# A change to a kernel

A Trainium2 kernel in raw Bass. Each change is traced through the code before it is run; then its result is given, and at the end why.

## The inputs

From the reference program:

~~~python
kernel_name = 'mk_adj_preln_d1_adj_r2_a1190a'
_drawn_inputs = setup_inputs
def setup_inputs(seed: int=0):
    np.random.seed(seed)
    _w = jnp.asarray
    def _rec_inputs():
        import jax
        import jax.numpy as jnp
        _gk = jax.random.key(seed)
        x = -0.0005207 + 1.001 * jax.random.normal(jax.random.fold_in(_gk, 1), (4096, 128), jnp.float32)
        _a = jax.random.bernoulli(jax.random.fold_in(_gk, 2), 0.00195312, (4096, 4096))
        _a = jnp.logical_or(_a, jnp.eye(4096, dtype=bool))
        _af = _a.astype(jnp.float32)
        _af = _af * jax.random.uniform(jax.random.fold_in(_gk, 3), (4096, 4096), jnp.float32, 0.05, 1)
        adj = _af
        return (x, adj)
    x, adj = _rec_inputs()
    def _L0_gnn_setup():
        import jax, jax.numpy as jnp
        import numpy as np
        D_IN = 128
        D_ATTN = 64
        STEPS = 2
        TOP_P = 0.9
        TAU = 1.0
        LN_EPS = 1e-05
        N_NODES = 4096
        def _top_p_attention(X, W1, W2, W3):
            q = X @ W1.T @ W2.T
            k = X @ W3.T
            logits = q @ k.T / TAU
            probs = jax.nn.softmax(logits, axis=-1)
            idx = jnp.argsort(-probs, axis=-1)
            sp = jnp.take_along_axis(probs, idx, axis=-1)
            cs = jnp.cumsum(sp, axis=-1)
            keep_sorted = cs - sp < TOP_P
            rows = jnp.arange(probs.shape[0])[:, None]
            mask = jnp.zeros(probs.shape, dtype=bool).at[rows, idx].set(keep_sorted)
            A = probs * mask
            return A / jnp.maximum(A.sum(-1, keepdims=True), 1e-12)
        key = jax.random.key(seed)
        ks = jax.random.split(key, 8)
        N, d, da, steps = (N_NODES, D_IN, D_ATTN, STEPS)
        X = jax.random.normal(ks[0], (N, d), dtype=jnp.float32)
        S = jax.random.uniform(ks[1], (N, N), dtype=jnp.float32)
        W1 = jax.random.normal(ks[2], (da, d), dtype=jnp.float32) / np.sqrt(d)
        W2 = jax.random.normal(ks[3], (da, da), dtype=jnp.float32) / np.sqrt(da)
        W3 = jax.random.normal(ks[4], (da, d), dtype=jnp.float32) / np.sqrt(d)
        U1 = jax.random.normal(ks[5], (steps, d, d), dtype=jnp.float32) / np.sqrt(d)
        U2 = jax.random.normal(ks[6], (steps, d, d), dtype=jnp.float32) / np.sqrt(d)
        ln_g = jnp.ones((d,), dtype=jnp.float32)
        ln_b = jnp.zeros((d,), dtype=jnp.float32)
        return {'X': X, 'S': S, 'W1': W1, 'W2': W2, 'W3': W3, 'U1': U1, 'U2': U2, 'ln_g': ln_g, 'ln_b': ln_b}
    _L0_gnn_all = _L0_gnn_setup()
    _L0_gnn_in = {k: v for k, v in _L0_gnn_all.items() if k in ('W1', 'W2', 'W3', 'U1', 'U2', 'ln_g', 'ln_b')}
    del _L0_gnn_all
    return {'x': x, 'adj': adj, 'L0_gnn_W1': _L0_gnn_in['W1'], 'L0_gnn_W2': _L0_gnn_in['W2'], 'L0_gnn_W3': _L0_gnn_in['W3'], 'L0_gnn_U1': _L0_gnn_in['U1'], 'L0_gnn_U2': _L0_gnn_in['U2'], 'L0_gnn_ln_g': _L0_gnn_in['ln_g'], 'L0_gnn_ln_b': _L0_gnn_in['ln_b']}
def setup_inputs(seed=0):
    import zlib
    import numpy as np
    out = dict(_drawn_inputs(seed))
    spreads = {'L0_gnn_ln_g': (1.0, 0.2), 'L0_gnn_ln_b': (0.0, 0.1)}
    factors = {}
    for name, (base, spread) in spreads.items():
        noise = np.random.default_rng([zlib.crc32(name.encode()), seed]).standard_normal(out[name].shape)
        drawn = base * np.exp(spread * noise) if base else spread * noise
        out[name] = jnp.asarray(drawn.astype(out[name].dtype))
    for name, factor in factors.items():
        out[name] = (out[name] * factor).astype(out[name].dtype)
    return out
~~~

## The kernel

This version passes the check below. Parts that the changes do not touch are left out, as marked.

~~~python
import math
from contextlib import ExitStack
import concourse.bass as bass
from concourse import mybir
F32 = mybir.dt.float32
BF16 = mybir.dt.bfloat16
I32 = mybir.dt.int32
U8 = mybir.dt.uint8
ALU = mybir.AluOpType
ACT = mybir.ActivationFunctionType
AX = mybir.AxisListType
P = 128
STEPS = 2
TOP_P = 0.9
LN_EPS = 1e-5
BANK = 512
BISECTIONS = 42
ROUND = 4e-6
GUESSES = (2, 3)
PASSES = (2, 3)
FIT = (((1036.006, 31.52957, 187.3382, 12.39108, -1976.677), (0.2168218, 2.57589, 0.1679492, -29.09772),
        (0.3511833, 0.5193884, -165.1593), (0.03148887, -11.18061), (936.4665,)),
       ((3064.828, 84.69452, 56.84225, 20.79385, -5429.973), (0.5793702, 1.001703, 0.2991108, -74.41246),
        (0.3296734, -3.690579, -51.25389), (-0.006668411, -16.91651), (2407.304,)))
ROOT = 1.0 / 64
AHEAD = 13.0
AHEAD_AGAIN = 14.0
SHRINK = 80.0
FEW = 30.0
LOWEST = -60.0
PIECES = 16
ROUNDS = 5
def program(nc, x, adj, adj_t, w1, w2_t, w3_t, u1_t, u2_t, ln_g, ln_b, eye, out):
    N, D = x.shape
    DA = w1.shape[0]
    NT = N // P
    LN2 = math.log(2.0)
    LOG_SCALE, LOG_SHIFT = LN2 * 2.0 ** -23, (0.043 - 127) * LN2
    LOG_NODES = math.log(N / math.sqrt(2 * math.pi))
    PAIRS = NT // 2
    CHUNK = 2 * BANK
    BUFS = 4
    NC = N // CHUNK
    NB = N // BANK
    JC = 4
    AB = 4
    AC = NT // JC
    FILLS = NT * NB + 2 * PAIRS
    xa_dram = nc.dram_tensor("xa_next", [N, D], F32, kind="Internal").ap()
    xf_dram = nc.dram_tensor("xf_next", [N, D], F32, kind="Internal").ap()
    z_dram = nc.dram_tensor("z_sum", [N, D], F32, kind="Internal").ap()
    def tiled(ap):
        return ap.rearrange("(t p) d -> p t d", p=P)
    with ExitStack() as ctx:
        def sb(name, shape, dt=F32):
            return ctx.enter_context(nc.sbuf_tensor(name, shape, dt))
        def sem(name):
            return ctx.enter_context(nc.semaphore(name))
        ps_logits = ctx.enter_context(nc.psum_tensor("ps_logits", [P, 2, CHUNK], F32))
        ps_turn = ctx.enter_context(nc.psum_tensor("ps_turn", [P, 2, BANK], F32))
        ps_att = ctx.enter_context(nc.psum_tensor("ps_att", [P, BANK], F32))
        ps_adj = ctx.enter_context(nc.psum_tensor("ps_adj", [P, BANK], F32))
        xa = sb("xa", [P, NT, D])
        xf = sb("xf", [P, NT, D])
        bufs = sb("bufs", [P, BUFS, N])
        probs_t = sb("probs_t", [P, NT, 2 * P])
        q_ab = sb("q_ab", [P, N], BF16)
        q_ac = sb("q_ac", [P, N], BF16)
        k_ab = sb("k_ab", [P, N], BF16)
        k_ba = sb("k_ba", [P, N], BF16)
        k_ca = sb("k_ca", [P, N], BF16)
        adj_buf = sb("adj_buf", [P, AB, JC, 2 * P])
        att_t = sb("att_t", [P, 2 * P])
        adj_out_t = sb("adj_out_t", [P, 2 * P])
        fin = sb("fin", [P, 2, 2, 2 * D])
        z_base = fin[:, 0, :, D:2 * D]
        z_pair = sb("z_pair", [P, 2, D])
        eye_sb = sb("eye_sb", [P, P])
        root = sb("root", [P, 1])
        wq2 = sb("wq2", [D, 2, DA])
        wk2 = sb("wk2", [D, 2, DA])
        u_eye = sb("u_eye", [D, 2, 2 * D])
        u_last = sb("u_last", [D, 2, D])
        row_inv = sb("row_inv", [P, NT])
        kept_inv = sb("kept_inv", [P, NT])
        kept = sb("kept", [P, NT])
        chunk_max = sb("chunk_max", [P, NC])
        neg_max = sb("neg_max", [P, BUFS])
        stat = sb("stat", [P, 6, NT])
        moment = sb("moment", [P, 3 * NT])
        model = sb("model", [P, 10, NT])
        gram = sb("gram", [P, D])
        gram_half = sb("gram_half", [P, DA])
        key_gram = sb("key_gram", [DA, DA], BF16)
        key_parts = sb("key_parts", [P, NB + 1])
        key_sum = sb("key_sum", [P, 2], BF16)
        ones_half = sb("ones_half", [P, 1], BF16)
        s = sb("s", [P, 12])
# ... lines 99 to 101 left out
        unused = sb("unused", [P, N], U8)
        q_spread = below[0:DA, 0:N // 2].bitcast(BF16)
        w1_sb = below[0:DA, 0:D]
        w2t_sb = below[0:DA, D:D + DA]
        MOST = NT - 2
        z_most = bufs[:, 0, 0:MOST * D].rearrange("p (t d) -> p t d", d=D)
        adj_rows = xf[:].rearrange("p t d -> p (t d)")
        squares = bufs[:, 1, :].rearrange("p (t d) -> p t d", d=D)
        gain = q_ab[:, 0:2 * D].bitcast(F32)
        shift = q_ab[:, 2 * D:4 * D].bitcast(F32)
        small = sb("small", [P, 8 * PIECES])
        window = sb("window", [P, 8 * ROUNDS])
# ... lines 114 to 128 left out
        minus_half = sb("minus_half", [P, 1])
        def build_tile(tile, tiles=2):
            return probs_t[:, tile:tile + tiles, :].rearrange("p a b -> p (a b)")
        x_t = [build_tile(2 * i) for i in range(2)]
        rest = [[build_tile(4 + 4 * i + 2 * w) for w in range(2)] for i in range(2)]
# ... lines 134 to 173 left out
        turn_full = sem("turn_full")
        turn_free = sem("turn_free")
        att_done = sem("att_done")
        att_copied = sem("att_copied")
        adj_done = sem("adj_done")
        adj_copied = sem("adj_copied")
        adj_loaded = [sem(f"adj_loaded{c}") for c in range(AB)]
        adj_used = sem("adj_used")
# ... lines 182 to 199 left out
        norm_parts = ((z_most, MOST, slice(0, MOST)), (z_pair[:], NT - MOST, slice(MOST, NT)))
        block = ctx.enter_context(nc.Block())
        def fill_of_turn(step, t):
            return FILLS * step + NB * t + 2 * max(0, (t - 1) // 2)
        def fill_of_finish(step, p):
            return fill_of_turn(step, min(2 * p + 2, NT - 1)) + NB
# ... lines 206 to 209 left out
        def passes(step, t):
            return PASSES[0] * t if step == 0 else PASSES[0] * NT + PASSES[1] * t
        STORES = 3
        def stored_before(step, p):
            return 16 * (STORES * p if step == 0 else STORES * PAIRS + p)
        @block.sync
        def _(sp):
# ... lines 217 to 226 left out
            def load_adj(step, p, chunks):
                n = AC * (PAIRS * step + p)
                for c in chunks:
                    src = adj_t[c * JC * P:(c + 1) * JC * P, bass.ts(p, 2 * P)].rearrange("(j q) i -> q j i", q=P)
                    if n + c >= AB:
                        sp.wait_ge(adj_used, n - AB + c + 1)
                    sp.dma_start(adj_buf[:, c % AB], src).then_inc(adj_loaded[c % AB], 16)
            def rows(ap, p):
                return tiled(ap)[:, bass.ts(p, 2), :]
            def store(step, p):
                sp.wait_ge(z_ready, PAIRS * step + p + 1)
                sp.dma_start(rows(z_dram, p), z_pair[:]).then_inc(stored, 16)
                if step == 0:
                    sp.dma_start(rows(xa_dram, p), fin[:, 0, :, D:2 * D]).then_inc(stored, 16)
                    sp.dma_start(rows(xf_dram, p), fin[:, 1, :, D:2 * D]).then_inc(stored, 16)
            def load_base(p):
                if p > 0:
                    sp.wait_ge(z_ready, PAIRS + p)
                sp.dma_start(z_base, rows(z_dram, p)).then_inc(z_base_loaded, 16)
# ... lines 246 to 280 left out
        def _(pe):
            pe.wait_ge(loaded_w, 16 * 11)
            for half in range(2):
                mm = pe.matmul(ps_att[:, half * DA:(half + 1) * DA], w1_sb, w2t_sb, start=True, stop=True)
            mm.then_inc(wq_ready, 1)
            def build_qk(step):
                for g in range(NB):
                    n = NB * step + g
                    if step == 0 and g == 0:
                        pe.wait_ge(normed, 1)
                        pe.wait_ge(w_ready, 1)
                    if step == 1 and g == 0:
                        pe.wait_ge(xa_most_loaded, 16)
                        pe.wait_ge(turn_free, FILLS)
                    if step == 1 and g == NB - 1:
                        pe.wait_ge(xa_last_loaded, 16)
                    turn_x(step, g)
                    for j in range(BANK // P):
                        rows = xa[:, 4 * g + j, :]
                        mm = pe.matmul(ps_att[:, 0:D], rows, rows, start=(g == 0 and j == 0),
                                       stop=(g == NB - 1 and j == BANK // P - 1))
                    if g > 0:
                        product(n - 1)
                mm.then_inc(gram_ready, 1)
                product(NB * step + NB - 1)
            def gram_of_keys(step):
                pe.wait_ge(gram_copied, step + 1)
                pe.matmul(ps_adj[:, 0:DA], gram[:], wk2[:, 0, :], start=True, stop=True).then_inc(half_ready, 1)
                pe.wait_ge(half_copied, step + 1)
                pe.matmul(ps_adj[0:DA, DA:2 * DA], wk2[:, 0, :], gram_half[:], start=True, stop=True)\
                    .then_inc(key_gram_ready, 1)
            def moments_of(step):
                pe.wait_ge(key_gram_copied, step + 1)
                for g in range(NB):
                    n = NB * step + g
                    if g >= 2:
                        pe.wait_ge(spread_used, n - 1)
                    pe.matmul((ps_att, ps_adj)[g % 2][0:DA, :], key_gram[:], q_ab[0:DA, g * BANK:(g + 1) * BANK],
                              start=True, stop=True).then_inc(spread_ready, 1)
                pe.wait_ge(key_sum_ready, step + 1)
                for t in range(NT):
                    pe.matmul(ps_turn[:, 0, 2 * t:2 * t + 2], q_ab[:, bass.ts(t, P)], key_sum[:], start=True, stop=True)
                pe.wait_ge(spread_used, NB * (step + 1))
                for t in range(NT):
                    mm = pe.matmul(ps_turn[:, 0, 2 * NT + t:2 * NT + t + 1], q_spread[:, bass.ts(t, P)], ones_half[0:DA, :],
                                   start=True, stop=True)
                mm.then_inc(moments_ready, 1)
            def turn_x(step, g):
                n = NB * step + g
                if n >= 2:
                    pe.wait_ge(xt_copied, n - 1)
                for j in range(BANK // P):
                    mm = pe.transpose(ps_turn[:, g % 2, j * P:(j + 1) * P], xa[:, 4 * g + j, :], eye_sb[:])
                mm.then_inc(xt_ready, 1)
            def product(n):
                pe.wait_ge(xt_copied, n + 1)
                if n >= 2:
                    pe.wait_ge(part1_sub, 2 * (n - 1))
                for w, weight in enumerate((wq2, wk2)):
                    mm = pe.matmul(ps_logits[:, n % 2, w * BANK:(w + 1) * BANK], weight[:].rearrange("p a b -> p (a b)"),
                                   x_t[n % 2], start=True, stop=True)
                mm.then_inc(qk_ready, 1)
            def logits_of(step, t, chunks=range(NC)):
                for c in chunks:
                    n = NC * NT * step + NC * t + c
                    if n >= 2:
                        pe.wait_ge(logits_taken, n - 1)
                    for b in range(2):
                        dst = ps_logits[:, c % 2, b * BANK:(b + 1) * BANK]
                        cols = slice((2 * c + b) * BANK, (2 * c + b + 1) * BANK)
                        for m, (q, k) in enumerate(((q_ab, k_ab), (q_ab, k_ba), (q_ac, k_ca))):
                            mm = pe.matmul(dst, q[:, bass.ts(t, P)], k[:, cols], start=(m == 0), stop=(m == 2))
                    mm.then_inc(logits_ready, 1)
            def turn(step, t):
                base = fill_of_turn(step, t)
                buf = t % BUFS
                pe.wait_ge(masked, NT * step + t + 1)
                for f in range(NB):
                    if base + f >= 2:
                        pe.wait_ge(turn_free, base + f - 1)
                    for j in range(BANK // P):
                        blk = BANK // P * f + j
                        mm = pe.transpose(ps_turn[:, f % 2, j * P:(j + 1) * P], bufs[:, buf, blk * P:(blk + 1) * P],
                                          eye_sb[:])
                    mm.then_inc(turn_full, 1)
            def att_product(step, p, tiles):
                if 0 in tiles:
                    pe.wait_ge(turn_free, fill_of_turn(step, 2 * p + 1) + NB)
                    if PAIRS * step + p > 0:
                        pe.wait_ge(att_copied, PAIRS * step + p)
                for j in tiles:
                    mm = pe.matmul(ps_att[:, 0:2 * P], xa[:, j, :], probs_t[:, j, :], start=(j == 0), stop=(j == NT - 1))
                if NT - 1 in tiles:
                    mm.then_inc(att_done, 1)
            def adj_product(step, p, chunks):
                n = PAIRS * step + p
                xf_in = xa if step == 0 else xf
                for c in chunks:
                    if c == 0 and n > 0:
                        pe.wait_ge(adj_copied, n)
                    pe.wait_ge(adj_loaded[c % AB], (n * (AC // AB) + c // AB + 1) * 16)
                    for j in range(JC):
                        mm = pe.matmul(ps_adj[:, 0:2 * P], xf_in[:, JC * c + j, :], adj_buf[:, c % AB, j, :],
                                       start=(c == 0 and j == 0), stop=False, skip_group_check=True)
                    mm.then_inc(adj_used, 1)
                if AC - 1 not in chunks:
                    return
                for tile in range(2):
                    mm = pe.matmul(ps_adj[:, tile * P:(tile + 1) * P], xf_in[:, 2 * p + tile, :], eye_sb[:], start=False,
                                   stop=(tile == 1), skip_group_check=True)
                mm.then_inc(adj_done, 1)
            def finish(step, p):
                n = PAIRS * step + p
                base = fill_of_finish(step, p)
                width = 2 * D if step == 0 else D
                for b, (src, ready) in enumerate(((att_t, att_copied), (adj_out_t, adj_copied))):
                    pe.wait_ge(ready, n + 1)
                    pe.wait_ge(turn_free, base + b - 1)
                    for tile in range(2):
                        mm = pe.matmul(ps_turn[:, b, tile * 2 * D:tile * 2 * D + width], src[:, tile * P:(tile + 1) * P],
                                       (u_eye if step == 0 else u_last)[:, b, :], start=True, stop=True)
                    mm.then_inc(turn_full, 1)
            for step in range(STEPS):
                build_qk(step)
                gram_of_keys(step)
                pe.wait_ge(qk_split, NB * (step + 1))
                pe.wait_ge(k_ca_placed, NB * (step + 1))
                pe.wait_ge(k_ba_placed, NB * (step + 1))
                logits_of(step, 0)
                moments_of(step)
                logits_of(step, 1)
                logits_of(step, 2)
                pe.wait_ge(moments_copied, step + 1)
                if step == 1:
                    pe.wait_ge(xf_most_loaded, 16)
                    pe.wait_ge(xf_last_loaded, 16)
                for t in range(NT + 1):
                    p, odd = t // 2, t % 2
                    ahead = t + 3 < NT
                    if t > 0:
                        turn(step, t - 1)
                    if ahead:
                        logits_of(step, t + 3, range(0, 2))
                    if odd:
                        adj_product(step, p, range(0, AC // 2))
                    elif p > 0:
                        att_product(step, p - 1, range(0, NT // 2))
                    if ahead:
                        logits_of(step, t + 3, range(2, NC))
                    if odd:
                        adj_product(step, p, range(AC // 2, AC))
                        if p > 0:
                            finish(step, p - 1)
                    elif p > 0:
                        att_product(step, p - 1, range(NT // 2, NT))
                finish(step, PAIRS - 1)
        @block.scalar
        def _(act):
            def load_rows(t):
                if t > 0:
                    act.wait_ge(rows_summed, t)
                act.dma_start(adj_rows, adj[t * P:(t + 1) * P, :]).then_inc(rows_loaded, 16)
            def sum_rows(t):
                act.wait_ge(rows_loaded, 16 * (t + 1))
                act.activation(adj_rows, adj_rows, ACT.Copy, accum_out=row_sum[:, t:t + 1]).then_inc(rows_summed, 1)
            load_rows(0)
            act.wait_ge(squared, 1)
            act.activation(bufs[:, 0, :], xa[:].rearrange("p t d -> p (t d)"), ACT.Square).then_inc(squared, 1)
            act.wait_ge(squared, 3)
            act.activation(stat[:, 3, :], stat[:, 2, :], ACT.Sqrt).then_inc(squared, 1)
            act.wait_ge(wq_ready, 1)
            act.activation(wq2[:].rearrange("p a b -> p (a b)"), ps_att[:, 0:2 * DA], ACT.Copy).then_inc(w_ready, 1)
            def build_qk(step):
                first, end = NB * step, NB * (step + 1)
                lo, hi = slice(0, DA), slice(DA, 2 * DA)
                take_x(first)
                for n in range(first, end):
# ... lines 458 to 465 left out
                    for w in range(2):
                        act.activation(part[i][w][0], ps_logits[:, i, w * BANK:(w + 1) * BANK], ACT.Copy,
                                       accum_out=key_parts[:, n - first:n - first + 1] if w else None)\
                            .then_inc(part1_ready, 1)
# ... lines 470 to 472 left out
                    act.wait_ge(part1_ready, 4 * n + 4)
                    cols = slice((n - first) * BANK, (n - first + 1) * BANK)
                    act.activation(k_ba[lo, cols], part[i][1][1][lo, :], ACT.Copy)
                    act.activation(k_ba[hi, cols], part[i][1][0][hi, :], ACT.Copy).then_inc(k_ba_placed, 1)
            def take_x(n):
                act.wait_ge(xt_ready, n + 1)
                if n >= 2:
                    act.wait_ge(qk_ready, n - 1)
                act.activation(x_t[n % 2], ps_turn[:, n % 2, :], ACT.Copy).then_inc(xt_copied, 1)
            def copy_grams(step):
                act.wait_ge(gram_ready, step + 1)
                act.activation(gram[:], ps_att[:, 0:D], ACT.Copy).then_inc(gram_copied, 1)
                act.wait_ge(half_ready, step + 1)
                act.activation(gram_half[:], ps_adj[:, 0:DA], ACT.Copy).then_inc(half_copied, 1)
                act.wait_ge(key_gram_ready, step + 1)
                act.activation(key_gram[:], ps_adj[0:DA, DA:2 * DA], ACT.Copy).then_inc(key_gram_copied, 1)
            def exp_of(step, t):
                n, buf = NT * step + t, t % BUFS
                act.wait_ge(max_ready, n + 1)
                for half in range(2):
                    cols = slice(half * (N // 2), (half + 1) * (N // 2))
                    act.activation(bufs[:, buf, cols], bufs[:, buf, cols], ACT.Exp, bias=neg_max[:, buf:buf + 1],
                                   accum_out=half_mass[:, buf, half:half + 1]).then_inc(exp_ready, 1)
            def evaluate(step, t):
                n, buf = NT * step + t, t % BUFS
                before = passes(step, t)
                act.wait_ge(guess_ready, guess_count[step, t, 0])
                act.activation(point[:, buf, 0:1], expo[:, buf, 0:1], ACT.Exp).then_inc(point_ready, 1)
                act.wait_ge(point_ready, n + 1)
                act.wait_ge(exp_ready, 2 * n + 2)
                act.wait_ge(eval_ready, before)
                act.activation(unused[:], bufs[:, buf, :], ACT.Relu, scale=-1.0, bias=point[:, buf, 0:1],
                               accum_out=raw[:, buf, 0:1]).then_inc(eval_ready, 1)
                act.wait_ge(density_ready, n + 1)
                act.activation(point[:, buf, 1:3], expo[:, buf, 1:3], ACT.Exp).then_inc(nodes_ready, 1)
                act.wait_ge(eval_ready, before + 1)
                act.activation(unused[:], bufs[:, buf, :], ACT.Sign, scale=-1.0, bias=point[:, buf, 0:1],
                               accum_out=raw[:, buf, 1:2]).then_inc(eval_ready, 1)
            def count_again(step, t):
                buf = t % BUFS
                act.wait_ge(guess_ready, guess_count[step, t, 1])
                act.wait_ge(eval_ready, passes(step, t) + 2)
                act.activation(unused[:], bufs[:, buf, :], ACT.Sign, scale=-1.0, bias=point[:, buf, 3:4],
                               accum_out=raw[:, buf, 2:3]).then_inc(eval_ready, 1)
            def take_turned(step, t):
                base, par = fill_of_turn(step, t), t % 2
                for f in range(NB):
                    act.wait_ge(turn_full, base + f + 1)
                    act.activation(probs_t[:, 4 * f:4 * f + 4, par * P:(par + 1) * P],
                                   ps_turn[:, f % 2, :].rearrange("p (j i) -> p j i", i=P),
                                   ACT.Copy).then_inc(turn_free, 1)
            def copy_adj(step, p):
                n = PAIRS * step + p
                act.wait_ge(adj_done, n + 1)
                if n > 0:
                    act.wait_ge(turn_full, fill_of_finish(step, p - 1) + 2 if p > 0 else FILLS * step)
                act.activation(adj_out_t[:], ps_adj[:, 0:2 * P], ACT.Copy).then_inc(adj_copied, 1)
            def copy_att(step, p):
                n = PAIRS * step + p
                act.wait_ge(att_done, n + 1)
                act.activation(att_t[:], ps_att[:, 0:2 * P], ACT.Copy).then_inc(att_copied, 1)
            def take_finished(step, p, b):
                width = 2 * D if step == 0 else D
                base = fill_of_finish(step, p)
                act.wait_ge(turn_full, base + b + 1)
                if b == 0:
                    act.wait_ge(kept_ready, PAIRS * step + p + 1)
                    if PAIRS * step + p > 0:
                        act.wait_ge(stored, stored_before(step, p))
                        act.wait_ge(z_ready, PAIRS * step + p)
                elif step == 0:
                    act.wait_ge(row_inv_ready, p + 1)
                inv = kept_inv if b == 0 else row_inv
                for tile in range(2):
                    last = act.activation(fin[:, b, tile, 0:width], ps_turn[:, b, tile * 2 * D:tile * 2 * D + width],
                                          ACT.Copy, scale=inv[:, bass.ds(2 * p + tile, 1)])
                    last.then_inc(fin_ready, 1)
                act.drain().then_inc(turn_free, 1)
            def square(half):
                act.wait_ge(final_stat, 4 * half + 1)
                z, _, tiles = norm_parts[half]
                act.activation(squares[:, tiles, :], z, ACT.Square).then_inc(final_stat, 1)
            def root(half):
                act.wait_ge(final_stat, 4 * half + 3)
                tiles = norm_parts[half][2]
                act.activation(stat[:, 3, tiles], stat[:, 2, tiles], ACT.Sqrt).then_inc(final_stat, 1)
            for step in range(STEPS):
                build_qk(step)
                act.wait_ge(qk_split, NB * (step + 1))
                act.wait_ge(k_ca_placed, NB * (step + 1))
                act.wait_ge(k_ba_placed, NB * (step + 1))
                copy_grams(step)
                exp_of(step, 0)
                act.wait_ge(moments_ready, step + 1)
                act.activation(moment[:], ps_turn[:, 0, 0:3 * NT], ACT.Copy).then_inc(moments_copied, 1)
                exp_of(step, 1)
                evaluate(step, 0)
                if step == 1:
                    count_again(step, 0)
                    evaluate(step, 1)
                for t in range(NT):
                    p, odd = t // 2, t % 2
                    if t > 0:
                        if step == 0:
                            load_rows(t)
                        take_turned(step, t - 1)
                    if not odd and p > 0:
                        copy_adj(step, p - 1)
                    if odd and p > 0:
                        copy_att(step, p - 1)
                    if step == 0 and t + 1 < NT:
# ... lines 584 to 606 left out
        def _(pool):
# ... lines 608 to 612 left out
            def add_z(step, p):
                n = PAIRS * step + p
                restart()
                pool.wait_ge(fin_ready, 4 * (n + 1))
                if n > 0:
                    pool.wait_ge(stored, stored_before(step, p))
                link(pool.tensor_tensor(z_pair[:], fin[:, 0, :, 0:D], fin[:, 1, :, 0:D], ALU.add))
                if step == 0:
                    pool.tensor_tensor(z_pair[:], z_pair[:], xa[:, bass.ts(p, 2), :], ALU.add).then_inc(z_ready, 1)
                else:
                    pool.wait_ge(z_base_loaded, (p + 1) * 16)
                    pool.tensor_tensor(z_pair[:], z_pair[:], z_base, ALU.add).then_inc(z_ready, 1)
            links = [0]
            def link(ins):
                links[0] += 1
                ins.then_inc(pool_seq, 1)
                pool.wait_ge(pool_seq, links[0])
            def beside(ins):
                links[0] += 1
                ins.then_inc(pool_seq, 1)
            def restart():
                pool.sem_clear(pool_seq)
                links[0] = 0
            mul, add, sub, low, high = ALU.mult, ALU.add, ALU.subtract, ALU.min, ALU.max
            mean, var, inv_sd, density_sd, base, c_0, c_a, c_u, tmp = (model[:, i, :] for i in range(9))
            def prepare(step):
                (k_00, k_0a, k_0r, k_0v, k_0u), (_, k_ar, k_av, _), (k_rr, k_rv, k_ru), (k_vv, k_vu), _ = FIT[step]
# ... lines 640 to 648 left out
                beside(pool.tensor_scalar(density_sd, inv_sd, math.sqrt(0.5), None, mul))
                link(pool.tensor_copy(base, inv_sd.bitcast(I32)))
                beside(pool.tensor_scalar(base, base, LOG_SCALE, LOG_SHIFT + LOG_NODES, mul, add))
                beside(pool.tensor_scalar(c_a, inv_sd, k_ar, k_0a, mul, add))
                beside(pool.tensor_scalar(c_u, inv_sd, k_ru, k_0u, mul, add))
# ... lines 654 to 666 left out
            def first_guess(step, t):
# ... lines 668 to 689 left out
                beside(pool.tensor_scalar(tilt, qi, density_sd[:, of], None, mul))
                link(pool.tensor_scalar(minus_log_n, qi, qi, base[:, of], mul, sub))
                link(pool.tensor_scalar(minus_log_n, minus_log_n, 0.0, None, low))
                pool.sem_inc(density_ready, 1)
# ... lines 694 to 749 left out
            def place_k(step):
                lo, hi = slice(0, DA), slice(DA, 2 * DA)
                for g in range(NB):
                    n = NB * step + g
                    cols = slice(g * BANK, (g + 1) * BANK)
                    parts = part[n % 2][1]
                    pool.wait_ge(part3_ready, n + 1)
                    pool.tensor_copy(k_ca[lo, cols], parts[2][lo, :])
                    pool.tensor_copy(k_ca[hi, cols], parts[0][hi, :]).then_inc(k_ca_placed, 1)
            for step in range(STEPS):
                place_k(step)
# ... lines 761 to 785 left out
        def _(dve):
            chain = [0]
            def link(ins):
                chain[0] += 1
                ins.then_inc(dve_seq, 1)
                dve.wait_ge(dve_seq, chain[0])
            def restart():
                dve.sem_clear(dve_seq)
                chain[0] = 0
            def spread(v):
                return v.unsqueeze(2).to_broadcast([P, NT, D])
# ... lines 797 to 800 left out
            link(dve.tensor_reduce(stat[:, 0, :], xa[:], AX.X, ALU.add))
            link(dve.tensor_scalar(stat[:, 1, :], stat[:, 0, :], 1.0 / D, None, ALU.mult))
            dve.tensor_tensor(xa[:], xa[:], spread(stat[:, 1, :]), ALU.subtract).then_inc(squared, 1)
            dve.wait_ge(squared, 2)
            link(dve.tensor_reduce(stat[:, 0, :], bufs[:, 0, :].rearrange("p (t d) -> p t d", d=D), AX.X, ALU.add))
            dve.tensor_scalar(stat[:, 2, :], stat[:, 0, :], 1.0 / D, LN_EPS, ALU.mult, ALU.add).then_inc(squared, 1)
            dve.wait_ge(squared, 4)
            link(dve.reciprocal(stat[:, 4, :], stat[:, 3, :]))
            link(dve.tensor_tensor(xa[:], xa[:], spread(stat[:, 4, :]), ALU.mult))
            dve.tensor_scalar(xa[:], xa[:], 0.0, None, ALU.max).then_inc(normed, 1)
            def build_qk(step):
                lo, hi = slice(0, DA), slice(DA, 2 * DA)
                for g in range(NB):
                    n = NB * step + g
                    i = n % 2
                    cols = slice(g * BANK, (g + 1) * BANK)
                    for w in range(2):
                        dve.wait_ge(part1_ready, 4 * n + w + 1)
                        dve.tensor_tensor(rest[i][w], ps_logits[:, i, w * BANK:(w + 1) * BANK], part[i][w][0],
                                          ALU.subtract).then_inc(part1_sub, 1)
                    for w in (1, 0):
                        if w == 1:
                            dve.tensor_copy(q_ab[lo, cols], part[i][0][0][lo, :])
                            dve.tensor_copy(q_ac[lo, cols], part[i][0][0][lo, :])
                            dve.tensor_copy(k_ab[lo, cols], part[i][1][0][lo, :])
                        dve.wait_ge(part1_ready, 4 * n + 2 + w + 1)
                        ins = dve.tensor_tensor(part[i][w][2], rest[i][w], part[i][w][1], ALU.subtract)
                        if w == 1:
                            ins.then_inc(part3_ready, 1)
                            dve.tensor_copy(k_ab[hi, cols], part[i][1][1][hi, :])
                        else:
                            link(ins)
                            dve.tensor_copy(q_ab[hi, cols], part[i][0][1][hi, :])
                            dve.tensor_copy(q_ac[hi, cols], part[i][0][2][hi, :]).then_inc(qk_split, 1)
                dve.wait_ge(part1_ready, 4 * NB * (step + 1))
                link(dve.tensor_reduce(key_parts[:, NB:NB + 1], key_parts[:, 0:NB], AX.X, ALU.add))
                link(dve.tensor_copy(key_sum[:, 0:1], key_parts[:, NB:NB + 1]))
                dve.tensor_tensor(key_sum[:, 1:2], key_parts[:, NB:NB + 1], key_sum[:, 0:1], ALU.subtract)\
                    .then_inc(key_sum_ready, 1)
            def spread_moments(step):
                for g in range(NB):
                    n = NB * step + g
                    cols = slice(g * BANK, (g + 1) * BANK)
                    dve.wait_ge(spread_ready, n + 1)
                    dve.tensor_tensor(q_spread[:, cols], (ps_att, ps_adj)[g % 2][0:DA, :], q_ab[0:DA, cols], ALU.mult)\
                        .then_inc(spread_used, 1)
            def take(step, t, c):
                n, buf = NT * step + t, t % BUFS
                dve.wait_ge(logits_ready, NC * n + c + 1)
                if c == 0 and n >= BUFS:
                    last = n - BUFS
                    dve.wait_ge(turn_full, fill_of_turn(last // NT, last % NT) + NB)
                if c == 0 and n > 0:
                    dve.wait_ge(max_ready, n)
                dve.tensor_scalar(bufs[:, buf, c * CHUNK:(c + 1) * CHUNK], ps_logits[:, c % 2, :], 1.0, None,
                                  ALU.mult, ALU.max, accum_out=chunk_max[:, c:c + 1]).then_inc(logits_taken, 1)
            def maximum(step, t):
                n, buf = NT * step + t, t % BUFS
                dve.wait_ge(logits_taken, NC * n + NC)
                dve.tensor_reduce(neg_max[:, buf:buf + 1], chunk_max[:], AX.X, ALU.max, negate=True)\
                    .then_inc(max_ready, 1)
            assert NC == 4
            mul, add, sub, is_lt, is_le, is_ge, is_gt = (ALU.mult, ALU.add, ALU.subtract, ALU.is_lt, ALU.is_le,
                                                         ALU.is_ge, ALU.is_gt)
            goal, low, high, mid, mass, up, gate, cut, tail, lack, over, spare = (s[:, i:i + 1] for i in range(12))
            none, eighth, least, short = (tests[:, i:i + 1] for i in (0, 1, 2, 3))
            cut_test, mass_test, most = (tests[:, i:i + 1] for i in (5, 8, 11))
            left, right = tests[:, 0:4], tests[:, 2:12:3]
            b2 = flags[:, 3:4]
            def all_bad(other=lambda: None):
                link(dve.transpose(bad_t[:], bad[:]))
                link(dve.tensor_reduce(bad_any[:, 0:1], bad_t[:], AX.X, ALU.max))
                for quad in range(1, 4):
                    chain[0] += 1
                    dve.tensor_copy(bad_any[0:1, quad:1 + quad], bad_any[32 * quad:32 * quad + 1, 0:1]).then_inc(dve_seq, 1)
                dve.wait_ge(dve_seq, chain[0])
                chain[0] += 1
                dve.tensor_reduce(bad_any[0:1, 5:6], bad_any[0:1, 0:4], AX.X, ALU.max).then_inc(dve_seq, 1)
                other()
                dve.wait_ge(dve_seq, chain[0])
                return dve.value_load(bad_any[0:1, 5:6].bitcast(I32))
            def window_cut(e, par, between=lambda: None):
                total, top = mass_of[:, par:par + 1], top_of[:, par:par + 1]
                link(dve.scalar_tensor_tensor(out=below[:], in0=e, scalar=top, in1=e, op0=is_le, op1=mul, accum_out=tail))
                link(dve.tensor_scalar(lack, total, TOP_P - 1.0, tail, mul, add))
                width = N // PIECES
                for i in range(PIECES):
                    chain[0] += 1
                    dve.max(small[:, 8 * i:8 * i + 8], below[:, i * width:(i + 1) * width]).then_inc(dve_seq, 1)
                chain[0] += 2
                dve.tensor_scalar(least, total, -ROUND, lack, mul, add).then_inc(dve_seq, 1)
# ... lines 892 to 911 left out
            def window_failed():
                link(dve.tensor_reduce(bad[:, 0:1], flags[:, 0:3], AX.X, ALU.max))
                link(dve.tensor_scalar(cut, cut_test, 1.0, None, mul))
                link(dve.scalar_tensor_tensor(out=window_tmp[:], in0=window[:], scalar=cut, in1=window[:], op0=is_gt,
                                              op1=mul, accum_out=over))
# ... lines 917 to 954 left out
            def drop_ties(e):
                link(dve.reciprocal(up, cut))
                link(dve.tensor_scalar(gate, lack, over, up, sub, mul))
                link(dve.tensor_scalar(gate, gate, 0.5, 1.0, ALU.max, add))
                link(dve.tensor_scalar(below[:], e, cut, None, ALU.is_equal))
                link(dve.tensor_tensor_scan(below[:], below[:], below[:], 0.0, add, ALU.max))
                link(dve.scalar_tensor_tensor(out=below[:], in0=below[:], scalar=gate, in1=e, op0=is_ge, op1=mul))
                link(dve.scalar_tensor_tensor(out=e, in0=below[:], scalar=cut, in1=e, op0=ALU.not_equal, op1=mul))
            def search(step, t):
                par = t % BUFS
                e = bufs[:, par, :]
                ahead = t + 3 < NT
                def take_two(c):
                    if ahead:
                        take(step, t + 3, c)
                        take(step, t + 3, c + 1)
# ... lines 971 to 1010 left out
            def invert_rows(p):
                dve.wait_ge(rows_summed, 2 * p + 2)
                link(dve.tensor_scalar(row_tmp[:], row_sum[:, bass.ts(p, 2)], 1.0, None, ALU.add))
                dve.reciprocal(row_inv[:, bass.ts(p, 2)], row_tmp[:]).then_inc(row_inv_ready, 1)
# ... lines 1015 to 1027 left out
            for half, (z, n, tiles) in enumerate(norm_parts):
                def over_rows(v):
                    return v.unsqueeze(2).to_broadcast([P, n, D])
# ... lines 1031 to 1034 left out
                link(dve.tensor_reduce(stat[:, 0, tiles], z, AX.X, ALU.add))
                link(dve.tensor_scalar(stat[:, 1, tiles], stat[:, 0, tiles], 1.0 / D, None, ALU.mult))
                dve.tensor_tensor(z, z, over_rows(stat[:, 1, tiles]), ALU.subtract).then_inc(final_stat, 1)
                dve.wait_ge(final_stat, 4 * half + 2)
                link(dve.tensor_reduce(stat[:, 0, tiles], squares[:, tiles, :], AX.X, ALU.add))
                dve.tensor_scalar(stat[:, 2, tiles], stat[:, 0, tiles], 1.0 / D, LN_EPS, ALU.mult, ALU.add)\
                    .then_inc(final_stat, 1)
                link(dve.tensor_tensor(z, z, gain.unsqueeze(1).to_broadcast([P, n, D]), ALU.mult))
                dve.wait_ge(final_stat, 4 * half + 4)
                link(dve.reciprocal(stat[:, 4, tiles], stat[:, 3, tiles]))
                link(dve.tensor_tensor(z, z, over_rows(stat[:, 4, tiles]), ALU.mult))
                if half == 0:
                    dve.wait_ge(shifted, 1)
                dve.tensor_tensor(xf[:, tiles, :], xf[:, tiles, :], z, ALU.add).then_inc(final_ready, 1)
def kernel(x, adj, L0_gnn_W1, L0_gnn_W2, L0_gnn_W3, L0_gnn_U1, L0_gnn_U2, L0_gnn_ln_g, L0_gnn_ln_b):
# ... lines 1050 to 1066 left out
    args = [nc.dram_tensor(n, a.shape, F32, kind="ExternalInput").ap() for n, a in arrays.items()]
    out = nc.dram_tensor("out", arrays["x"].shape, F32, kind="ExternalOutput").ap()
# ... lines 1069 to 1072 left out
~~~

## The check

Each version is built for the chip and then run in the instruction-level simulator with its race detector on. The run must end, and the outputs must be finite and agree with the reference within bounds. A version can fail by a data race, a semaphore race, a deadlock, NaN or inf, wrong values, a read of memory that it has not written, or a refusal by the build. The simulator fills memory that was never written with NaN and refuses most reads of bytes that still belong to an earlier tile.

## Change 1, to the kernel above

~~~diff
--- before.py
+++ after.py
@@ -40,6 +40,7 @@
     PAIRS = NT // 2
     CHUNK = 2 * BANK
     BUFS = 4
+    BANKS = 3
     NC = N // CHUNK
     NB = N // BANK
     JC = 4
@@ -57,9 +58,9 @@
         def sem(name):
             return ctx.enter_context(nc.semaphore(name))
         ps_logits = ctx.enter_context(nc.psum_tensor("ps_logits", [P, 2, CHUNK], F32))
-        ps_turn = ctx.enter_context(nc.psum_tensor("ps_turn", [P, 2, BANK], F32))
-        ps_att = ctx.enter_context(nc.psum_tensor("ps_att", [P, BANK], F32))
-        ps_adj = ctx.enter_context(nc.psum_tensor("ps_adj", [P, BANK], F32))
+        ps_turn = ctx.enter_context(nc.psum_tensor("ps_turn", [P, BANKS, BANK], F32))
+        ps_out = ctx.enter_context(nc.psum_tensor("ps_out", [P, BANK], F32))
+        ps_att, ps_adj = ps_out[:, 0:2 * P], ps_out[:, 2 * P:4 * P]
         xa = sb("xa", [P, NT, D])
         xf = sb("xf", [P, NT, D])
         bufs = sb("bufs", [P, BUFS, N])
@@ -315,7 +316,7 @@
                     n = NB * step + g
                     if g >= 2:
                         pe.wait_ge(spread_used, n - 1)
-                    pe.matmul((ps_att, ps_adj)[g % 2][0:DA, :], key_gram[:], q_ab[0:DA, g * BANK:(g + 1) * BANK],
+                    pe.matmul(ps_turn[0:DA, 1 + g % 2, :], key_gram[:], q_ab[0:DA, g * BANK:(g + 1) * BANK],
                               start=True, stop=True).then_inc(spread_ready, 1)
                 pe.wait_ge(key_sum_ready, step + 1)
                 for t in range(NT):
@@ -356,18 +357,17 @@
                 buf = t % BUFS
                 pe.wait_ge(masked, NT * step + t + 1)
                 for f in range(NB):
-                    if base + f >= 2:
-                        pe.wait_ge(turn_free, base + f - 1)
+                    if base + f >= BANKS:
+                        pe.wait_ge(turn_free, base + f - BANKS + 1)
                     for j in range(BANK // P):
                         blk = BANK // P * f + j
-                        mm = pe.transpose(ps_turn[:, f % 2, j * P:(j + 1) * P], bufs[:, buf, blk * P:(blk + 1) * P],
+                        mm = pe.transpose(ps_turn[:, (base + f) % BANKS, j * P:(j + 1) * P], bufs[:, buf, blk * P:(blk + 1) * P],
                                           eye_sb[:])
                     mm.then_inc(turn_full, 1)
             def att_product(step, p, tiles):
                 if 0 in tiles:
                     pe.wait_ge(turn_free, fill_of_turn(step, 2 * p + 1) + NB)
-                    if PAIRS * step + p > 0:
-                        pe.wait_ge(att_copied, PAIRS * step + p)
+                    pe.wait_ge(adj_copied, PAIRS * step + p + 1)
                 for j in tiles:
                     mm = pe.matmul(ps_att[:, 0:2 * P], xa[:, j, :], probs_t[:, j, :], start=(j == 0), stop=(j == NT - 1))
                 if NT - 1 in tiles:
@@ -377,7 +377,7 @@
                 xf_in = xa if step == 0 else xf
                 for c in chunks:
                     if c == 0 and n > 0:
-                        pe.wait_ge(adj_copied, n)
+                        pe.wait_ge(att_copied, n)
                     pe.wait_ge(adj_loaded[c % AB], (n * (AC // AB) + c // AB + 1) * 16)
                     for j in range(JC):
                         mm = pe.matmul(ps_adj[:, 0:2 * P], xf_in[:, JC * c + j, :], adj_buf[:, c % AB, j, :],
@@ -395,9 +395,9 @@
                 width = 2 * D if step == 0 else D
                 for b, (src, ready) in enumerate(((att_t, att_copied), (adj_out_t, adj_copied))):
                     pe.wait_ge(ready, n + 1)
-                    pe.wait_ge(turn_free, base + b - 1)
+                    pe.wait_ge(turn_free, base + b - BANKS + 1)
                     for tile in range(2):
-                        mm = pe.matmul(ps_turn[:, b, tile * 2 * D:tile * 2 * D + width], src[:, tile * P:(tile + 1) * P],
+                        mm = pe.matmul(ps_turn[:, (base + b) % BANKS, tile * 2 * D:tile * 2 * D + width], src[:, tile * P:(tile + 1) * P],
                                        (u_eye if step == 0 else u_last)[:, b, :], start=True, stop=True)
                     mm.then_inc(turn_full, 1)
             for step in range(STEPS):
@@ -519,7 +519,7 @@
                 for f in range(NB):
                     act.wait_ge(turn_full, base + f + 1)
                     act.activation(probs_t[:, 4 * f:4 * f + 4, par * P:(par + 1) * P],
-                                   ps_turn[:, f % 2, :].rearrange("p (j i) -> p j i", i=P),
+                                   ps_turn[:, (base + f) % BANKS, :].rearrange("p (j i) -> p j i", i=P),
                                    ACT.Copy).then_inc(turn_free, 1)
             def copy_adj(step, p):
                 n = PAIRS * step + p
@@ -544,7 +544,7 @@
                     act.wait_ge(row_inv_ready, p + 1)
                 inv = kept_inv if b == 0 else row_inv
                 for tile in range(2):
-                    last = act.activation(fin[:, b, tile, 0:width], ps_turn[:, b, tile * 2 * D:tile * 2 * D + width],
+                    last = act.activation(fin[:, b, tile, 0:width], ps_turn[:, (base + b) % BANKS, tile * 2 * D:tile * 2 * D + width],
                                           ACT.Copy, scale=inv[:, bass.ds(2 * p + tile, 1)])
                     last.then_inc(fin_ready, 1)
                 act.drain().then_inc(turn_free, 1)
@@ -842,7 +842,7 @@
                     n = NB * step + g
                     cols = slice(g * BANK, (g + 1) * BANK)
                     dve.wait_ge(spread_ready, n + 1)
-                    dve.tensor_tensor(q_spread[:, cols], (ps_att, ps_adj)[g % 2][0:DA, :], q_ab[0:DA, cols], ALU.mult)\
+                    dve.tensor_tensor(q_spread[:, cols], ps_turn[0:DA, 1 + g % 2, :], q_ab[0:DA, cols], ALU.mult)\
                         .then_inc(spread_used, 1)
             def take(step, t, c):
                 n, buf = NT * step + t, t % BUFS
~~~

### Trace

1. The hunks in order.
- `BANKS = 3` is added.
- `ps_turn` goes from 2 to 3 banks. `ps_att` and `ps_adj` become the column halves 0:256 and 256:512 of one new bank, `ps_out`.
- PE `moments_of`: the spread product now goes to `ps_turn[0:DA, 1 + g % 2, :]`.
- PE `turn`: the bank is `(base + f) % BANKS`, and the `turn_free` wait has distance 3.
- PE `att_product`: the wait is now `adj_copied >= n + 1`, without a condition.
- PE `adj_product`: the wait is now `att_copied >= n`.
- PE `finish`: bank and `turn_free` distance as in `turn`.
- ACT `take_turned` and `take_finished`: the bank is `(base + .) % BANKS`.
- DVE `spread_moments` reads `ps_turn[0:DA, 1 + g % 2, :]`.

2. PSUM space and shapes. `ps_logits` is 2 x 1024 x 4 = 8192 bytes, `ps_turn` 3 x 2048 = 6144, `ps_out` 2048: 16384 bytes, exactly the 8 banks. Printed uses of `ps_att` reach column 256 at most (`0:2 * P`), the others 128. `ps_adj` likewise reaches 256, with tiles at 0:128 and 128:256. Both 512-wide users (the spread products and their DVE reads) were moved. No printed slice leaves its half.

3. New operands. The spread matmul writes fp32 [64, 512], one whole bank from partition 0. DVE reads one PSUM input and `q_ab` from SBUF, and writes SBUF, which the PSUM page of the Trainium skill permits (at most one tensor input from PSUM). PE writes those bytes before `spread_ready`, and DVE waits for n + 1.

4. Are banks 1 and 2 of `ps_turn` idle when `moments_of` starts? In step 0, bank 1 held x fills g = 1, 3, 5, 7, read by ACT in `take_x`. The last `product` has waited `xt_copied >= 8`, so the reads are finished. Bank 2 is unused. In step 1, `pe.wait_ge(turn_free, FILLS)` with FILLS = 32*8 + 2*16 = 288 drains every fill first, and the last x fill is covered by `xt_copied >= 16`. For g = 2, n = 2 the wait is `spread_used >= 1`, which frees bank 1. For g = 7 it is `>= 6`, which means g = 5 is consumed, also bank 2. That distance is right.

5. Do the later moment products collide? They write bank 0 while DVE may still read banks 1 or 2, which are different banks. The second loop waits `spread_used >= NB * (step + 1)`, so DVE has left banks 1 and 2 before any later `turn`. ACT reads bank 0 into `moment`, and PE waits `moments_copied` before the t loop. Fills 0, 1, 2 of step 0 carry no `turn_free` wait (base + f < 3). Those two waits protect bank 0 and banks 1 and 2.

6. Fill numbering. `fill_of_turn`: t = 0, 1, 2, 3, 4 gives 0, 8, 16, 26, 34. `finish(0)` has base 16 + 8 = 24, filling 24 and 25, between `turn(2)` and `turn(3)`. In the middle, `turn(5)` starts at 44 and `finish(1)` takes 42 and 43. At the end `finish(14)` takes 276 and 277, `turn(31)` 278 to 285, `finish(15)` 286 and 287. PE issues them in this order, so the numbers are consecutive and bank = fill mod 3 gives a proper ring. Step 1 starts at 288, which is 0 mod 3, and any residue would work after the full drain.

7. Ring distance. Fill k reuses the bank of k - 3, drained when `turn_free >= k - 2`. The code waits `base + f - 3 + 1` = k - 2. For `finish(0)`, b = 0: fill 24, bank 0, waits 22, so fill 21 is drained; b = 1: bank 1, waits 23. After a finish, fill 26 (bank 2) waits 24, so fill 23 is drained; fill 27 (bank 0) waits 25, which is the drain increment of fill 24. The ACT increment for a finished fill comes from `act.drain()`, after both tile reads. ACT is a strict FIFO, so the counts rise in fill order. PE and ACT use the same expression for the bank. The ring holds.

8. Shared bank, accumulation. Could a `start=True` in one half destroy an open group in the other? PE runs adj(0) wholly inside t = 1, att(0) inside t = 2, adj(1) inside t = 3, att(1) inside t = 4. Between the halves come only logits, in other banks. The adj group ends with its two `eye_sb` matmuls before att starts. The first att matmul clears written-bits of the bank, not data, and the adj sum is already complete and copied. The first matmul of each group spans all 256 of its columns, so it overwrites. The gram group in `build_qk` has only `ps_logits` and `ps_turn` writes between its members. No group is broken.

9. Shared bank, collisions. ACT reads of one half must not meet PE writes of the other. `att_product(n)` waits `adj_copied >= n + 1`, so the ACT read of adj n is over. `adj_product(n)` at t = 2p + 1 waits `att_copied >= n`, so att n - 1 is read. The removed waits are carried over: att n - 1 copied is known from adj n earlier on PE, and adj n - 1 copied from att n - 1 earlier on PE. adj(0) of step 0 has no wait, but the preceding ACT readers are `gram`, `gram_half` and `key_gram`, closed by `gram_copied`, `half_copied` and `key_gram_copied`. Step 1's gram follows `finish(0, 15)`, which waited for both copies to reach 16. The initial `wq2` copy is covered by `w_ready`. PE and ACT never meet in `ps_out`.

10. Can the new waits deadlock? At t = 2, `att_product(0)` already waits `turn_free >= 16`, which needs ACT's `take_turned(1)`. ACT's next call is `copy_adj(0)`, needing `adj_done >= 1`, from PE t = 1. For p = 1 at t = 4, `copy_adj(1)` also needs `turn_full >= 26`, issued by `finish(0)` at PE t = 3. For step 1, p = 0, it needs 288, long reached. At t = 3, `adj_product(1)` waits `att_copied >= 1`. Before it PE ran `turn(2)`: its 8 fills over 3 banks cannot all issue unless ACT is inside `take_turned(2)`, and the next ACT call is `copy_att(0)`, needing `att_done >= 1` from PE t = 2. Hidden work of ACT's iteration 2 therefore precedes the point PE has passed. No cycle for t up to 31.

11. The last pair at PE t = 32: `att_product(15)` waits `adj_copied` 16 (32 in step 1). The ACT tail with `take_turned(31)`, `copy_adj(15)` and `copy_att(15)` lies in left-out lines. A tail that copied att before adj would hang; the loop's order, adj at even t, suggests the opposite, but it cannot be confirmed.

12. SBUF reuse with the looser ring. `probs_t` parity 0 is rewritten by `take_turned(2)` after `turn_full >= 17`, from a PE transpose issued after att(0), and matmuls complete in program order. `att_t` is rewritten after `att_done` n + 1, which follows `finish(n - 1)` on PE. `adj_out_t` keeps its `turn_full` wait. Three banks do not weaken any of these.

13. Weighing. No printed line gives a fault. The riskiest new access is the PE write of the att half of `ps_out` while ACT may read the adj half, closed by `pe.wait_ge(adj_copied, PAIRS * step + p + 1)`, with `pe.wait_ge(att_copied, n)` for the reverse. The remaining risk is a hang if the unseen ACT tail copies in the other order. The forecast is that the version passes.

Verdict before the run: it passes the check (chance of passing: 90 in 100).

### Result

The version passed the check. It also gave the right result on a Trainium2 chip.

## Why change 1 passed

A near version failed with a data race:

~~~text
PsumBankConflict: PSUM bank conflict (core 0): PE WRITE(ps_out) and the earlier Activation READ(ps_out) both use PSUM bank 7, partitions 0-31, and nothing orders them: the earlier instruction is Activation instruction #105 and engine PE is only synchronized with Activation instructions through #104.
Prior Instruction I-8464 : ACT Activation wait:S[adj_done]>=1 out=[dt.float32@adj_out_t_set:[[256, 128], [1, 256]]] in=[dt.float32@ps_out_set+256:[[512, 128], [1, 256]], 0, 1, 0] func=ActivationFunctionType.Copy  update:S[adj_copied]++1
[cut]
~~~

From that version to this one:

~~~diff
--- before.py
+++ after.py
@@ -368,6 +368,5 @@
                 if 0 in tiles:
                     pe.wait_ge(turn_free, fill_of_turn(step, 2 * p + 1) + NB)
-                    if PAIRS * step + p > 0:
-                        pe.wait_ge(att_copied, PAIRS * step + p)
+                    pe.wait_ge(adj_copied, PAIRS * step + p + 1)
                 for j in tiles:
                     mm = pe.matmul(ps_att[:, 0:2 * P], xa[:, j, :], probs_t[:, j, :], start=(j == 0), stop=(j == NT - 1))
@@ -379,5 +378,5 @@
                 for c in chunks:
                     if c == 0 and n > 0:
-                        pe.wait_ge(adj_copied, n)
+                        pe.wait_ge(att_copied, n)
                     pe.wait_ge(adj_loaded[c % AB], (n * (AC // AB) + c // AB + 1) * 16)
                     for j in range(JC):
~~~

`ps_att` and `ps_adj` are now two halves of one bank, `ps_out`. ACT's copy of one half can therefore meet PE's writes to the other, although no byte is shared. The PSUM page of the Trainium skill gives the rule: two engines on one bank and quadrant at once collide, even at disjoint columns. The message applies it to bank 7.

The near version kept the waits that suited two separate banks. Besides `turn_free`, its `att_product` waited only for an earlier `att_copied`, and for pair 0 of step 0 for neither copy. The message shows the result. The earlier ACT read starts at `ps_out_set+256`, waits `adj_done>=1` and updates `adj_copied`, so it is `copy_adj` for pair 0. PE then writes `ps_out`, likely the first matmul of `att_product(0, 0)`, while synchronized with ACT only through #104, and the read is #105.

In this version `pe.wait_ge(adj_copied, PAIRS * step + p + 1)` puts that read before the att half is written. The reverse pair, `copy_att` of pair n - 1 against `adj_product` of pair n, is ordered by `pe.wait_ge(att_copied, n)`. A version lacking only that wait was not run. The two waits also finish each group and its copy before a `start=True` in the other half clears written-bits.

The trace in hindsight. The forecast was right. Step 9 decided it: it named both directions of the shared bank and the waits that close them, and showed that the two removed waits still follow from PE's order. Step 8 closed the clearing of written-bits. Recounted: `finish(0)` fills 24 and 25, `finish(15)` fills 286 and 287, and fill k waits for k - 2. Step 11 rested on ACT's left-out tail and left a possible hang open; the passing run settles that the tail does not hang, without printing its order. The run on the chip also gave the right result.

To carry over. When two PSUM tensors are merged into one bank, check that each engine's write to one half waits for the other engine's read of the other half, in both directions and for the first pair too. Waits written per tensor no longer suffice.
